# A change to a kernel

A Trainium2 kernel in Tile for eight cores. Each change is traced through the code before it is run; then its result is given, and at the end why.

## The inputs

The reference program's inputs, by name, type and shape, before any split over the cores:

~~~text
x: bfloat16 [32, 128, 64, 64]
L0_conv_kernels: bfloat16 [4, 128, 128, 3, 3]
L0_conv_fc_w: bfloat16 [4, 128]
L0_conv_fc_b: bfloat16 [4]
L1_attn_w_down: bfloat16 [16, 128]
L1_attn_b_down: bfloat16 [16]
L1_attn_in_proj_w: bfloat16 [48, 16]
L1_attn_in_proj_b: bfloat16 [48]
L1_attn_out_proj_w: bfloat16 [16, 16]
L1_attn_out_proj_b: bfloat16 [16]
L1_attn_w_up: bfloat16 [128, 16]
L1_attn_b_up: bfloat16 [128]
L1_attn_gate: bfloat16 [1]
L1_attn_ln_gamma: bfloat16 [128]
L1_attn_ln_beta: bfloat16 [128]
L1_ffn_W: bfloat16 [128, 128]
L1_ffn_V: bfloat16 [128, 128]
L1_ffn_gamma: bfloat16 [128]
L1_ffn_beta: bfloat16 [128]
~~~

## The kernel

This version passes the check below. Parts that the changes do not touch are left out, as marked.

~~~python
import numpy as np
import ml_dtypes
from concourse import mybir, bass
from concourse.libnrt import (
    PhysicalAddress,
    get_dma_mask_from_physical,
    logical_to_physical_core_id,
)
F32 = mybir.dt.float32
BF = mybir.dt.bfloat16
ACTF = mybir.ActivationFunctionType
ALU = mybir.AluOpType
NB, T = 4, 4096
WARM = 6
L = 32
NC_ = T // L
def input_shard_spec():
    return {"x": (("core_a", "core_b", "hbm"), None, None, None)}
def _consts():
    p = np.arange(128)
    ident = np.eye(128)
    cen = np.eye(128) - 1.0 / 128
# ... lines 23 to 25 left out
    par, h = p // 64, (p // 16) % 4
# ... lines 27 to 52 left out
def kernel(tc, ins, outs):
    nc = tc.nc
    out = outs[0]
    V, S, G, PE = nc.vector, nc.scalar, nc.gpsimd, nc.tensor
# ... lines 57 to 59 left out
    xbd = [nc.dram_tensor(f"xbd{b}", [4160, 16], BF) for b in range(NB)]
    sgd = [nc.dram_tensor(f"sgd{b}", [1, 4608], BF) for b in range(NB)]
    r2d = [nc.dram_tensor(f"r2d{b}", [64, 72], BF) for b in range(NB)]
    r3d = [nc.dram_tensor(f"r3d{b}", [64, 72], BF) for b in range(NB)]
    rx = nc.dram_tensor("rx", [8, NB, 128, T], BF)
    def mm(o, l, r, start=True, stop=True, **kw):
        return PE.matmul(o, lhsT=l, rhs=r, start=start, stop=stop, **kw)
    with tc.sbuf_pool(name="cst", bufs=1) as cp, tc.sbuf_pool(name="big", bufs=1) as bp:
        xt = [bp.tile([128, T], BF, name=f"xt{b}") for b in range(NB)]
        Z = bp.tile([128, NB, 32 + T], BF, name="Z")
# ... lines 70 to 74 left out
        cb = cp.tile([128, cbn.shape[1]], BF, name="cb")
        cf = cp.tile([128, cfn.shape[1]], F32, name="cf")
# ... lines 77 to 86 left out
        def load(name, shape, src, q=None):
            t = cp.tile(shape, BF, name=name)
            (q or G).dma_start(out=t[:], in_=src)
            return t
        kern = cp.tile([128, 4, 1152], BF, name="kern")
# ... lines 92 to 94 left out
        with nc.allow_non_contiguous_dma(reason="tiny weights"):
# ... lines 96 to 101 left out
            qk4 = cp.tile([4, 2, 4, 16], BF, name="qk4")
# ... lines 103 to 120 left out
        WA = cp.tile([128, 17], BF, name="WA")
        WUPr = cp.tile([128, 4, 128], BF, name="WUPr")
        WTL = cp.tile([128, 128], BF, name="WTL")
        MBD = cp.tile([128, 4, 128], BF, name="MBD")
        WV = cp.tile([128, 8, 21], BF, name="WV")
        wtT = cp.tile([128, 128], BF, name="wtT")
        wt = cp.tile([128, 128], F32, name="wt")
        vT = cp.tile([128, 128], BF, name="vT")
        sg = cp.tile([128, 1], F32, name="sg")
        shalf = cp.tile([128, 1], F32, name="shalf")
        epsc = cp.tile([128, 1], F32, name="epsc")
        V.memset(epsc[:], 1e-5)
        zrow = cp.tile([64, 16], BF, name="zrow")
# ... lines 134 to 136 left out
        zs = cp.tile([1, 512], BF, name="zs")
# ... lines 138 to 141 left out
        with tc.psum_pool(name="pst", bufs=2) as pp, tc.sbuf_pool(name="st", bufs=1) as sp:
            wdT = sp.tile([128, 16], BF, name="wdT")
            p = pp.tile([128, 128], F32, name="ps")
            mm(p[:, 0:16], wdn[:], ident[0:16, 0:16])
            V.tensor_copy(wdT[:], p[:, 0:16])
            p = pp.tile([128, 128], F32, name="ps")
# ... lines 148 to 154 left out
            wupTP = sp.tile([16, 128], BF, name="wupTP")
            p = pp.tile([128, 128], F32, name="ps")
            mm(p[0:16, :], wupn[:], cen)
            V.tensor_copy(wupTP[:], p[0:16, :])
            opx = sp.tile([16, 4, 32], BF, name="opx")
            V.memset(opx[:], 0.0)
            V.tensor_copy(opx[:, :, 0:16], opw[:].unsqueeze(1).to_broadcast([16, 4, 16]))
            p = pp.tile([128, 128], F32, name="ps")
            mm(p[0:16, 0:1], opwT[:], ip16b(sp, V, ipb))
            ovec = sp.tile([16, 1], BF, name="ovec")
            V.tensor_tensor(ovec[:], p[0:16, 0:1], opb[:], ALU.add)
            V.tensor_copy(opx[:, :, 16:17], ovec[:].unsqueeze(1).to_broadcast([16, 4, 1]))
            bupx = sp.tile([128, 4, 32], BF, name="bupx")
            V.memset(bupx[:], 0.0)
            V.tensor_copy(bupx[:, :, 16:17], bup[:].unsqueeze(1).to_broadcast([128, 4, 1]))
            p = pp.tile([128, 128], F32, name="ps")
# ... lines 171 to 174 left out
            p = pp.tile([128, 128], F32, name="ps")
            mm(p[:], bupx[:].rearrange("p a b -> p (a b)"), cen)
            V.tensor_scalar(WTL[:], p[:], sg[:, 0:1], rm[:, 3:4], ALU.mult, ALU.mult)
            qkR = sp.tile([4, 2, 4, 8, 16], BF, name="qkR")
# ... lines 179 to 181 left out
            for h in range(4):
                p = pp.tile([128, 128], F32, name="ps")
# ... lines 184 to 189 left out
            ipR = sp.tile([16, 2, 8, 16], BF, name="ipR")
            for s_ in range(2):
                V.tensor_copy(ipR[:, s_], ip16[:, 1 + s_].unsqueeze(1).to_broadcast([16, 8, 16]))
            bq = sp.tile([16, 5], BF, name="bq")
            V.tensor_scalar(bq[:], hm[0:16, :], ipb[:, 0:1], None, ALU.mult)
            p = pp.tile([128, 128], F32, name="ps")
            mm(p[:, 0:16], ipR[:, 1].rearrange("p a b -> p (a b)"), ident[0:16, 0:16])
            mm(p[:, 16:21], ipR[:, 0].rearrange("p a b -> p (a b)"), bq[:])
            V.tensor_tensor(
                WV[:], p[:, 0:21].unsqueeze(1).to_broadcast([128, 8, 21]),
                wvm.rearrange("p (a b) -> p a b", a=8), ALU.mult,
            )
            wT = sp.tile([128, 128], BF, name="wT")
            p = pp.tile([128, 128], F32, name="ps")
            mm(p[:], ffw[:], ident)
            V.tensor_copy(wT[:], p[:])
            p = pp.tile([128, 128], F32, name="ps")
            mm(p[:], cen, wT[:])
            V.tensor_copy(wtT[:], p[:])
            p = pp.tile([128, 128], F32, name="ps")
            mm(p[:], wT[:], cen)
            V.tensor_copy(wt[:], p[:])
            p = pp.tile([128, 128], F32, name="ps")
            mm(p[:], ffv[:], ident)
            V.tensor_copy(vT[:], p[:])
        bnst = cp.tile([128, NB * 8, 6], F32, name="bnst")
        from contextlib import ExitStack
        with ExitStack() as st:
# ... lines 218 to 220 left out
            ep = st.enter_context(tc.sbuf_pool(name="ep", bufs=6))
            pc = st.enter_context(tc.psum_pool(name="pc", bufs=1))
            psS = st.enter_context(tc.psum_pool(name="psS", bufs=2))
            psO = st.enter_context(tc.psum_pool(name="psO", bufs=1))
            psM = st.enter_context(tc.psum_pool(name="psM", bufs=2))
            NV = 3
            gps = [wk1.tile([128, 66 * 66 + 4], BF, name=f"gp{i}") for i in range(2)]
            SBS = [wk1.tile([128, 2, 1008], BF, name=f"SB{i}") for i in range(2)]
            VTs = [wk1.tile([128, 8, 4, 32], BF, name=f"VT{i}") for i in range(NV)]
            VRs = [wk1.tile([128, 8, 32], BF, name=f"VR{i}") for i in range(NV)]
# ... lines 231 to 235 left out
                G.memset(t_[:], 1.0)
            for t_ in VTs + VRs:
                G.memset(t_[:], 0.0)
            def conv_stage(b):
                x_ = xt[b]
                stt = wk.tile([128, 8, 6], F32, name="gst")
                for i in range(8):
                    V.bn_stats(stt[:, i, :], x_[:, 512 * i : 512 * i + 512])
                mv = wk.tile([128, 2], F32, name="mv")
                V.bn_aggr(mv[:], stt[:])
                mq = wk.tile([128, 2], F32, name="mq")
                V.tensor_copy(mq[:, 0:1], mv[:, 0:1])
                V.scalar_tensor_tensor(mq[:, 1:2], mv[:, 0:1], mv[:, 0:1], mv[:, 1:2], ALU.mult, ALU.add)
                p = psM.tile([128, 512], F32, name="pm")
                mm(p[:, 0:2], ga, mq[:])
                gs = wk.tile([128, 2], F32, name="gs")
                V.tensor_copy(gs[:], p[:, 0:2])
                sm = wk.tile([128, 8], F32, name="sm")
                V.tensor_scalar(sm[:, 0:1], gs[:, 0:1], gs[:, 0:1], -1.0, ALU.mult, ALU.mult)
                V.tensor_tensor(sm[:, 0:1], sm[:, 0:1], gs[:, 1:2], ALU.add)
                S.activation(sm[:, 1:2], sm[:, 0:1], ACTF.Ln, bias=epsc[:, 0:1])
                S.activation(sm[:, 2:3], sm[:, 1:2], ACTF.Exp, scale=-0.5)
                V.tensor_scalar(sm[:, 6:7], gs[:, 0:1], sm[:, 2:3], -1.0, ALU.mult, ALU.mult)
                g_ = gps[b % 2]
                gv = g_[:, 66 : 66 + 64 * 66].rearrange("p (h w) -> p h w", w=66)[:, :, 2:66]
                xv = x_[:].rearrange("p (h w) -> p h w", w=64)
                for q in range(4):
                    eng = V if b == 0 else G
                    eng.tensor_scalar(
                        gv[:, 16 * q : 16 * q + 16], xv[:, 16 * q : 16 * q + 16],
                        sm[:, 2:3], sm[:, 6:7], ALU.mult, ALU.add,
                    )
                V.tensor_scalar(sm[:, 3:4], mv[:, 0:1], gs[:, 0:1], sm[:, 2:3], ALU.subtract, ALU.mult)
                pb = wk.tile([128, 128], BF, name="pb")
                V.tensor_scalar(pb[:], sm[:, 3:4].to_broadcast([128, 128]), 1.0, None, ALU.mult)
                mm(p[:, 4:8], pb[:], fcw[:])
                cz = wk.tile([128, 12], F32, name="cz")
                V.tensor_tensor(cz[:, 0:4], p[:, 4:8], fcb[:], ALU.add)
                S.activation(cz[:, 4:8], cz[:, 0:4], ACTF.Exp, scale=-1.0)
                V.tensor_scalar(cz[:, 4:8], cz[:, 4:8], 1.0, None, ALU.add)
                V.reciprocal(cz[:, 4:8], cz[:, 4:8])
                V.tensor_reduce(sm[:, 4:5], cz[:, 4:8], mybir.AxisListType.X, ALU.max)
                V.tensor_scalar(cz[:, 4:8], cz[:, 4:8], sm[:, 4:5], None, ALU.subtract)
                S.activation(cz[:, 8:12], cz[:, 4:8], ACTF.Exp)
                V.tensor_reduce(sm[:, 5:6], cz[:, 8:12], mybir.AxisListType.X, ALU.add)
                V.reciprocal(sm[:, 5:6], sm[:, 5:6])
                V.tensor_scalar(cz[:, 8:12], cz[:, 8:12], sm[:, 5:6], None, ALU.mult)
                ck = wk.tile([128, 4, 128], BF, name="ck")
                for k in range(4):
                    V.tensor_scalar(ck[:, k, :], ident, cz[:, 8 + k : 9 + k], None, ALU.mult)
                wd = wk.tile([128, 9, 128], BF, name="wd")
                kv = kern[:].rearrange("p k (i t) -> p k i t", t=9)
                for grp in ((0, 4), (4, 8), (8, 9)):
                    p = psM.tile([128, 512], F32, name="pm")
                    for ti, tap in enumerate(range(*grp)):
                        for k in range(4):
                            mm(p[:, 128 * ti : 128 * ti + 128], kv[:, k, :, tap], ck[:, k, :], k == 0, k == 3)
                    n = grp[1] - grp[0]
                    V.tensor_copy(wd[:, grp[0] : grp[1], :].rearrange("p a b -> p (a b)"), p[:, 0 : 128 * n])
                for blk in range(8):
                    p = pc.tile([128, 512], F32, name="pconv")
                    for tap in range(9):
                        di, dj = tap // 3, tap % 3
                        o = (8 * blk + di) * 66 + 1 + dj
                        mm(
                            p[:],
                            wd[:, tap, :],
                            g_[:, o : o + 8 * 66].rearrange("p (h w) -> p h w", w=66)[:, :, 0:64],
                            tap == 0, tap == 8,
                        )
                    V.tensor_tensor(x_[:, 512 * blk : 512 * blk + 512], p[:], x_[:, 512 * blk : 512 * blk + 512], ALU.add)
            def batch_tiles(b):
                o = K()
                o.fp = wk.tile([128, 1008], BF, name="fp")
                o.fe = wk.tile([128, 1008], BF, name="fe")
                o.fo = wk.tile([128, 1008], BF, name="fo")
                o.fpr = wk.tile([128, 7, 8, 16], BF, name="fpr")
                o.sb = SBS[b % 2]
                o.sg2 = wk.tile([16, 4, 72], F32, name="sg2")
                o.ot = {}
                o.vs = None
                return o
            def ln1_chunk(b, o, k0, k1, w0, w1):
                x_ = xt[b]
                n = k1 - k0
                sq = wk.tile([128, 1280], BF, name="sq")
                G.tensor_tensor(sq[:, 0 : 128 * n], x_[:, 128 * k0 : 128 * k1], x_[:, 128 * k0 : 128 * k1], ALU.mult)
                p = psM.tile([128, 512], F32, name="pm")
                for i in range(n):
                    tk = 128 * (k0 + i)
                    mm(p[:, 18 * i : 18 * i + 17], x_[:, tk : tk + 128], WA[:])
                    mm(p[:, 18 * i + 17 : 18 * i + 18], sq[:, 128 * i : 128 * i + 128], onec)
                A = wk.tile([128, 10, 18], F32, name="A")
                V.tensor_copy(A[:, 0:n].rearrange("p i c -> p (i c)"), p[:, 0 : 18 * n])
                vr = wk.tile([128, 10], F32, name="vr")
                V.tensor_tensor(vr[:, 0:n], A[:, 0:n, 16], A[:, 0:n, 16], ALU.mult)
                V.tensor_tensor(vr[:, 0:n], A[:, 0:n, 17], vr[:, 0:n], ALU.subtract)
                lv = wk.tile([128, 10], F32, name="lv")
                S.activation(lv[:, 0:n], vr[:, 0:n], ACTF.Ln, bias=epsc[:, 0:1])
                rho = wk.tile([128, 10], F32, name="rho")
                S.activation(rho[:, 0:n], lv[:, 0:n], ACTF.Exp, scale=-0.5)
                sig = wk.tile([128, 10], BF, name="sig")
                S.activation(sig[:, 0:n], lv[:, 0:n], ACTF.Exp, scale=0.5)
                XB = wk.tile([128, 10, 16], BF, name="XB")
                V.tensor_tensor(A[:, 0:n, 0:16], A[:, 0:n, 0:16], rho[:, 0:n].unsqueeze(2).to_broadcast([128, n, 16]), ALU.mult)
                V.tensor_tensor(XB[:, 0:n], A[:, 0:n, 0:16], bdn[:].unsqueeze(1).to_broadcast([128, n, 16]), ALU.add)
                nc.sync.dma_start(
                    out=xbd[b][128 * k0 : 128 * k1, :].rearrange("(k p) d -> p k d", p=128), in_=XB[:, 0:n]
                )
                p = psM.tile([128, 512], F32, name="pm")
                mm(p[0:n, 0:128], sig[:, 0:n], ident)
                sgt = wk.tile([10, 128], BF, name="sgt")
                V.tensor_copy(sgt[0:n], p[0:n, 0:128])
                nc.sync.dma_start(out=sgd[b][0, 128 * k0 : 128 * k1].rearrange("(k p) -> k p", p=128), in_=sgt[0:n])
                nw = w1 - w0
                cs = slice(144 * w0, 144 * w1)
                for s_ in range(8):
                    t0 = 576 * w0 + 72 * s_
                    src = xbd[b][t0 : t0 + 144, :].rearrange("(m j) d -> j m d", j=16)
                    for w in range(w0, w1):
                        t0 = 576 * w + 72 * s_
                        nc.sync.dma_start(
                            out=o.fp[16 * s_ : 16 * s_ + 16, 144 * w : 144 * w + 144].rearrange("p (m d) -> p m d", d=16),
                            in_=xbd[b][t0 : t0 + 144, :].rearrange("(m j) d -> j m d", j=16),
                        )
                for r in range(4):
                    for par in range(2):
                        for w in range(w0, w1):
                            t0 = 576 * w + 144 * r + 72 * par
                            nc.sync.dma_start(
                                out=o.sb[32 * r : 32 * r + 17, par, 144 * w : 144 * w + 144],
                                in_=sgd[b][:, t0 : t0 + 144].to_broadcast([17, 144]),
                            )
                V.tensor_scalar(o.fe[:, cs], o.fp[:, cs], pm[:, 0:1], None, ALU.mult)
                V.tensor_scalar(o.fo[:, cs], o.fp[:, cs], pm[:, 1:2], None, ALU.mult)
                G.tensor_copy(
                    o.fpr[:, w0:w1],
                    o.fp[:, cs].rearrange("p (w c) -> p w c", c=144)[:, :, 128:144].unsqueeze(2).to_broadcast([128, nw, 8, 16]),
                )
            def sg_rows(b, o):
                sgr = wk.tile([16, 4, 72], BF, name="sgr")
                nc.sync.dma_start(out=sgr[:], in_=sgd[b][0, :].rearrange("(g k c) -> k g c", k=16, c=72))
                V.scalar_tensor_tensor(o.sg2[:], sgr[:], 1e-5, sgr[:], ALU.mult, ALU.mult)
            ROUNDS = [[(0, 0), (0, 1), (1, 0)], [(1, 1), (2, 0), (2, 1)], [(3, 0), (3, 1), None]]
            cnt = [0]
            def attn_step(b, o, w):
                c0 = 144 * w
                vi = cnt[0] % NV
                cnt[0] += 1
                VT, VR = VTs[vi], VRs[vi]
                fp, fe, fo = o.fp, o.fe, o.fo
                pg = psM.tile([128, 512], F32, name="pm")
                for h in range(4):
                    mm(pg[:, 128 * h : 128 * h + 128], MBD[:, h, :], fp[:, c0 : c0 + 128])
                Gs = wk3.tile([128, 4, 128], BF, name="Gs")
                if cnt[0] % 2:
                    V.tensor_copy(Gs[:].rearrange("p a b -> p (a b)"), pg[:])
                else:
                    S.copy(Gs[:].rearrange("p a b -> p (a b)"), pg[:])
                pv = psM.tile([128, 512], F32, name="pm")
                wvf = WV[:].rearrange("p a b -> p (a b)")
                for h in range(4):
                    mm(pv[:, 336 + 16 * h : 352 + 16 * h], MBD[:, h, :], fp[:, c0 + 128 : c0 + 144])
                mm(pv[:, 0:168], fp[:, c0 : c0 + 128], wvf)
                mm(pv[:, 168:336], o.fpr[:, w].rearrange("p a b -> p (a b)"), wvf)
                GsR = wk3.tile([128, 64], BF, name="GsR")
                V.tensor_copy(GsR[:], pv[:, 336:400])
                pvv = pv[:, 0:336].rearrange("p (m s c) -> p m s c", m=2, c=21)
                ee = wk3.tile([128, 2, 8, 5], BF, name="ee")
                S.activation(ee[:].rearrange("p m s c -> p (m s) c"), pv[:, 0:336].rearrange("p (a c) -> p a c", c=21)[:, :, 16:21], ACTF.Exp)
                VTf = VT[:].rearrange("p s h c -> p s (h c)")
                G.tensor_copy(VTf[:, :, 17:128:33], ee[:, 0, :, 1:5])
                G.tensor_copy(VT[:, :, 0, 16], ee[:, 0, :, 0])
                G.tensor_tensor(VR[:, :, 16:21], ee[:, 1], remm.rearrange("p (s c) -> p s c", c=5), ALU.mult)
                for h in range(4):
                    V.tensor_tensor(
                        VT[:, :, h, 4 * h : 4 * h + 4], pvv[:, 0, :, 4 * h : 4 * h + 4],
                        ee[:, 0, :, 1 + h : 2 + h].to_broadcast([128, 8, 4]), ALU.mult,
                    )
                V.tensor_tensor(
                    VR[:, :, 0:16].rearrange("p s (h c) -> p s h c", c=4),
                    pvv[:, 1, :, 0:16].rearrange("p s (h c) -> p s h c", c=4),
                    VR[:, :, 17:21].unsqueeze(3).to_broadcast([128, 8, 4, 4]), ALU.mult,
                )
                po = psO.tile([128, 512], F32, name="po")
                for rd, items in enumerate(ROUNDS):
                    es = []
                    for half in range(2):
                        ps = psS.tile([128, 2, 512], F32, name="ps")
                        for k, it in enumerate(items):
                            for i in range(2):
                                r = 2 * half + i
                                rs = slice(32 * r, 32 * r + 32)
                                me = fe[rs, c0 : c0 + 144].rearrange("p (t d) -> p d t", d=16)
                                mo = fo[rs, c0 : c0 + 144].rearrange("p (t d) -> p d t", d=16)
                                if it is not None:
                                    h, par = it
                                    mm(ps[:, i, 144 * k : 144 * k + 144], Gs[rs, h, :], mo if par else me)
                                else:
                                    lw = GsR[rs, :]
                                    mm(ps[0:64, i, 144 * k : 144 * k + 144], lw, me)
                                    mm(ps[64:128, i, 144 * k : 144 * k + 144], lw, mo)
                        e = ep.tile([128, 2, 432], BF, name="e")
                        S.activation(e[:], ps[:, :, 0:432], ACTF.Exp)
                        es.append(e)
                    for k, it in enumerate(items):
                        for r in range(4):
                            o_ = po[32 * r : 32 * r + 32, :]
                            ev = es[r // 2][:, r % 2, 144 * k : 144 * k + 144]
                            first = rd == 0 and k == 0
                            if it is not None:
                                h, par = it
                                mm(o_[:, 144 * par : 144 * par + 144], VT[:, 2 * r + par, h, :], ev, first, False, skip_group_check=True)
                            else:
                                for par in range(2):
                                    mm(o_[:, 144 * par : 144 * par + 144], VR[:, 2 * r + par, :], ev, False, par == 1, skip_group_check=True)
                OTs = wk.tile([128, 2, 144], BF, name="OTs")
                V.tensor_tensor(OTs[:], po[:, 0:288].rearrange("p (q c) -> p q c", q=2), o.sb[:, :, c0 : c0 + 144], ALU.mult)
                pd = psM.tile([128, 512], F32, name="pm")
                OTf = OTs[:].rearrange("p q c -> p (q c)")
                mm(pd[:, 0:288], dsel, OTf)
                ld = wk.tile([128, 288], F32, name="ld")
                S.activation(ld[:], pd[:, 0:288], ACTF.Ln)
                RB = wk.tile([128, 288], BF, name="RB")
                S.activation(RB[:], ld[:], ACTF.Exp, scale=-1.0)
                OT = wk3.tile([128, 2, 144], BF, name="OT")
                V.tensor_tensor(OT[:].rearrange("p q c -> p (q c)"), OTf, RB[:], ALU.mult)
                if w == 0:
                    V.tensor_scalar(OT[0:32, 0, 0:72], OT[0:32, 0, 0:72], 2.0, None, ALU.mult)
                if w == 6:
                    V.tensor_scalar(OT[96:128, 0, 72:144], OT[96:128, 0, 72:144], 2.0, None, ALU.mult)
                o.ot[w] = OT
            def up_step(b, o, w, vs, off):
                x_ = xt[b]
                for i in range(2):
                    T0 = 576 * w + 288 * i
                    p = psM.tile([128, 512], F32, name="pm")
                    tail = w == 6 and i == 1
                    n = 352 if tail else 288
                    ot = o.ot[w]
                    pcs = [(ot, 0, 2 * i, 0, 0, 144), (ot, 0, 2 * i + 1, 0, 144, 144), (ot, 1, 2 * i, 0, 72, 144)]
                    if not (w == 6 and i == 1):
                        pcs.append((ot, 1, 2 * i + 1, 0, 216, 72))
                    if i == 1:
                        pcs.append((ot, 1, 1, 72, 0, 72))
                    elif w > 0:
                        pcs.append((o.ot[w - 1], 1, 3, 72, 0, 72))
                    mm(p[:, 0:n], cen, x_[:, T0 : T0 + n], True, False, skip_group_check=True)
                    for k, (t_, par, r, c, d, ln) in enumerate(pcs):
                        mm(p[:, d : d + ln], WUPr[:, r, :], t_[:, par, c : c + ln], False, k == len(pcs) - 1 and not tail, skip_group_check=True)
                    if tail:
                        mm(p[:, 288:352], WTL[:], ot[:, 1, 72:136], False, True, skip_group_check=True)
                    V.tensor_copy(vs[:, off + 288 * i : off + 288 * i + n], p[:, 0:n])
            def rows(T0, n):
                k = 0
                while n > 0:
                    yield k, T0 + 72 * k, min(72, n)
                    n -= 72
                    k += 1
            def ln_group(b, o, g, vs):
                x_ = xt[b]
                T0 = 1152 * g
                n = 640 if g == 3 else 1152
                nr = 9 if g == 3 else 16
                ts = slice(T0, T0 + n)
                sq = wk.tile([128, 1152], BF, name="sq2")
                V.tensor_tensor(sq[:, 0:n], vs[:, 0:n], vs[:, 0:n], ALU.mult)
                p = psM.tile([128, 512], F32, name="pm")
                for k, t, ln in rows(0, n):
                    mm(p[0:32, 0:ln], ej[:, 31 - k : 63 - k], sq[:, t : t + ln], k == 0, k == nr - 1, skip_group_check=True)
                e1 = wk.tile([16, 72], F32, name="e1")
                V.tensor_tensor(e1[0:nr], p[0:nr, 0:72], o.sg2[0:nr, g, :], ALU.add)
                S.activation(e1[0:nr], e1[0:nr], ACTF.Ln)
                r2 = wk.tile([16, 72], BF, name="r2")
                S.activation(r2[0:nr], e1[0:nr], ACTF.Exp, scale=-0.5)
                nc.sync.dma_start(out=r2d[b][16 * g : 16 * g + nr, :], in_=r2[0:nr])
                rb = wk.tile([128, 1152], BF, name="rb")
                nc.sync.dma_start(
                    out=rb[:, 0:n], in_=r2d[b][16 * g : 16 * g + 16, :].rearrange("k p -> (k p)").unsqueeze(0)[:, 0:n].to_broadcast([128, n])
                )
                V.tensor_tensor(vs[:, 0:n], vs[:, 0:n], rb[:, 0:n], ALU.mult)
                V.tensor_scalar(vs[:, 0:n], vs[:, 0:n], lng[:, 0:1], lnb[:, 0:1], ALU.mult, ALU.add)
                G.tensor_tensor(x_[:, ts], x_[:, ts], vs[:, 0:n], ALU.add)
                sq = wk.tile([128, 1152], BF, name="sq3")
                G.tensor_tensor(sq[:, 0:n], x_[:, ts], x_[:, ts], ALU.mult)
                p = psM.tile([128, 512], F32, name="pm")
                for k, t, ln in rows(0, n):
                    mm(p[0:32, 0:ln], ej[:, 31 - k : 63 - k], x_[:, T0 + t : T0 + t + ln], k == 0, False, skip_group_check=True)
                for k, t, ln in rows(0, n):
                    mm(p[0:32, 72 : 72 + ln], ej[:, 31 - k : 63 - k], sq[:, t : t + ln], False, k == nr - 1, skip_group_check=True)
                e2 = wk.tile([16, 144], F32, name="e2")
                V.tensor_copy(e2[0:nr], p[0:nr, 0:144])
                V.tensor_tensor(e2[0:nr, 0:72], e2[0:nr, 0:72], e2[0:nr, 0:72], ALU.mult)
                V.tensor_tensor(e2[0:nr, 0:72], e2[0:nr, 72:144], e2[0:nr, 0:72], ALU.subtract)
                S.activation(e2[0:nr, 0:72], e2[0:nr, 0:72], ACTF.Ln, bias=epsc[0:nr, 0:1])
                r3 = wk.tile([16, 72], BF, name="r3")
                S.activation(r3[0:nr], e2[0:nr, 0:72], ACTF.Exp, scale=-0.5)
                nc.sync.dma_start(out=r3d[b][16 * g : 16 * g + nr, :], in_=r3[0:nr])
                rb = wk.tile([128, 1152], BF, name="rb3")
                nc.sync.dma_start(
                    out=rb[:, 0:n], in_=r3d[b][16 * g : 16 * g + 16, :].rearrange("k p -> (k p)").unsqueeze(0)[:, 0:n].to_broadcast([128, n])
                )
                V.tensor_tensor(Z[:, b, 32 + T0 : 32 + T0 + n], x_[:, ts], rb[:, 0:n], ALU.mult)
                for q in range(2 * g, 2 * g + 2):
                    p = psM.tile([128, 512], F32, name="pm")
                    mm(p[:], wtT[:], Z[:, b, 32 + 512 * q : 32 + 512 * q + 512])
                    V.bn_stats(bnst[:, 8 * b + q, :], p[:])
            CH0 = [(0, 6, 0, 1), (6, 10, 1, 2), (10, 15, 2, 3), (15, 19, 3, 4), (19, 24, 4, 5), (24, 28, 5, 6), (28, 32, 6, 7)]
            CH = [(0, 10, 0, 2), (10, 19, 2, 4), (19, 28, 4, 6), (28, 32, 6, 7)]
            ob = {}
            def prep(b):
                conv_stage(b)
                ob[b] = batch_tiles(b)
                for c in CH0 if b == 0 else CH:
                    ln1_chunk(b, ob[b], *c)
                sg_rows(b, ob[b])
            prep(0)
            for b in range(NB):
                o = ob[b]
                for g in range(4):
                    ws = range(2 * g, min(2 * g + 2, 7))
                    vs = wk.tile([128, 1152], BF, name="vs")
                    for w in ws:
                        attn_step(b, o, w)
                        up_step(b, o, w, vs, 576 * (w - 2 * g))
                        if w == 1 and b + 1 < NB:
                            prep(b + 1)
                    ln_group(b, o, g, vs)
        mvb = cp.tile([128, 2], F32, name="mvb")
        V.bn_aggr(mvb[:], bnst[:])
        mine = cp.tile([128, 2], F32, name="mine")
        V.tensor_copy(mine[:, 0:1], mvb[:, 0:1])
        V.scalar_tensor_tensor(mine[:, 1:2], mvb[:, 0:1], mvb[:, 0:1], mvb[:, 1:2], ALU.mult, ALU.add)
        every = cp.tile([128, 8, 2], F32, name="every")
        with tc.collective(replica_groups=[list(range(8))], shared_outs=[every[:]], sems=1) as cc:
# ... lines 571 to 573 left out
        tot = cp.tile([128, 2], F32, name="tot")
        V.tensor_reduce(tot[:], every[:].rearrange("p r f -> p f r"), mybir.AxisListType.X, ALU.add)
        V.tensor_scalar(tot[:], tot[:], 0.125, None, ALU.mult)
        bnv = cp.tile([128, 4], F32, name="bnv")
        V.tensor_scalar(bnv[:, 0:1], tot[:, 0:1], tot[:, 0:1], -1.0, ALU.mult, ALU.mult)
        V.tensor_tensor(bnv[:, 0:1], bnv[:, 0:1], tot[:, 1:2], ALU.add)
        S.activation(bnv[:, 1:2], bnv[:, 0:1], ACTF.Ln, bias=epsc[:, 0:1])
        S.activation(bnv[:, 1:2], bnv[:, 1:2], ACTF.Exp, scale=-0.5)
        V.tensor_tensor(bnv[:, 1:2], bnv[:, 1:2], bng[:], ALU.mult)
        V.tensor_scalar(bnv[:, 2:3], tot[:, 0:1], bnv[:, 1:2], -1.0, ALU.mult, ALU.mult)
        V.tensor_tensor(bnv[:, 2:3], bnv[:, 2:3], bnb[:], ALU.add)
        wsb = cp.tile([128, 128], BF, name="wsb")
        V.tensor_scalar(wsb[:], wt[:], bnv[:, 1:2], None, ALU.mult)
        wsT = cp.tile([128, 128], BF, name="wsT")
        with tc.sbuf_pool(name="yp", bufs=1) as yp, tc.sbuf_pool(name="yw", bufs=2) as yw, tc.psum_pool(
            name="psY", bufs=2
        ) as psY:
            p = psY.tile([128, 512], F32, name="pw")
            mm(p[:, 0:128], wsb[:], ident)
            V.tensor_copy(wsT[:], p[:, 0:128])
            Y = yp.tile([128, NB, T], BF, name="Y")
# ... lines 595 to 597 left out
            for grp in range(2):
                y0 = yw.tile([128, 2, NC_], BF, name=f"yw{grp}")
                V.memset(y0[:], 0.5)
                prev[grp] = y0[:]
            for l in range(-WARM, L):
                for grp in range(2):
                    bs = slice(2 * grp, 2 * grp + 2)
                    p = psY.tile([128, 2, NC_], F32, name=f"py{grp}")
# ... lines 606 to 610 left out
                    else:
                        y0 = yw.tile([128, 2, NC_], BF, name=f"yw{grp}")
# ... lines 613 to 646 left out
def ip16b(sp, V, ipb):
    t = sp.tile([16, 1], BF, name="bv")
    V.tensor_copy(t[:], ipb[:, 2:3])
    return t[:]
~~~

## The check

Each version is built for the chip and then run in the instruction-level simulator with its race detector on. The run must end, and the outputs must be finite and agree with the reference within bounds. A version can fail by a data race, a semaphore race, a deadlock, NaN or inf, wrong values, a read of memory that it has not written, or a refusal by the build. The simulator fills memory that was never written with NaN and refuses most reads of bytes that still belong to an earlier tile. Tile gives a tile its slot at its first write; tiles of one tag take their slots in the order in which the code first writes them, while other ready work may be reordered; a deadlock over slots is found when the kernel is built.

## Change 1, to the kernel above

~~~diff
--- before.py
+++ after.py
@@ -236,11 +236,16 @@
                 G.memset(t_[:], 1.0)
             for t_ in VTs + VRs:
                 G.memset(t_[:], 0.0)
-            def conv_stage(b):
+            CV = {}
+            def conv_stats(b):
                 x_ = xt[b]
                 stt = wk.tile([128, 8, 6], F32, name="gst")
                 for i in range(8):
                     V.bn_stats(stt[:, i, :], x_[:, 512 * i : 512 * i + 512])
+                CV[b] = stt
+            def conv_prep(b):
+                x_ = xt[b]
+                stt = CV[b]
                 mv = wk.tile([128, 2], F32, name="mv")
                 V.bn_aggr(mv[:], stt[:])
                 mq = wk.tile([128, 2], F32, name="mq")
@@ -292,18 +297,21 @@
                             mm(p[:, 128 * ti : 128 * ti + 128], kv[:, k, :, tap], ck[:, k, :], k == 0, k == 3)
                     n = grp[1] - grp[0]
                     V.tensor_copy(wd[:, grp[0] : grp[1], :].rearrange("p a b -> p (a b)"), p[:, 0 : 128 * n])
-                for blk in range(8):
-                    p = pc.tile([128, 512], F32, name="pconv")
-                    for tap in range(9):
-                        di, dj = tap // 3, tap % 3
-                        o = (8 * blk + di) * 66 + 1 + dj
-                        mm(
-                            p[:],
-                            wd[:, tap, :],
-                            g_[:, o : o + 8 * 66].rearrange("p (h w) -> p h w", w=66)[:, :, 0:64],
-                            tap == 0, tap == 8,
-                        )
-                    V.tensor_tensor(x_[:, 512 * blk : 512 * blk + 512], p[:], x_[:, 512 * blk : 512 * blk + 512], ALU.add)
+                CV[b] = (g_, wd)
+            def conv_blk(b, blk):
+                x_ = xt[b]
+                g_, wd = CV[b]
+                p = pc.tile([128, 512], F32, name="pconv")
+                for tap in range(9):
+                    di, dj = tap // 3, tap % 3
+                    o = (8 * blk + di) * 66 + 1 + dj
+                    mm(
+                        p[:],
+                        wd[:, tap, :],
+                        g_[:, o : o + 8 * 66].rearrange("p (h w) -> p h w", w=66)[:, :, 0:64],
+                        tap == 0, tap == 8,
+                    )
+                V.tensor_tensor(x_[:, 512 * blk : 512 * blk + 512], p[:], x_[:, 512 * blk : 512 * blk + 512], ALU.add)
             def batch_tiles(b):
                 o = K()
                 o.fp = wk.tile([128, 1008], BF, name="fp")
@@ -312,8 +320,7 @@
                 o.fpr = wk.tile([128, 7, 8, 16], BF, name="fpr")
                 o.sb = SBS[b % 2]
                 o.sg2 = wk.tile([16, 4, 72], F32, name="sg2")
-                o.ot = {}
-                o.vs = None
+                o.ot, o.kv, o.es, o.vs, o.ln = {}, {}, {}, {}, {}
                 return o
             def ln1_chunk(b, o, k0, k1, w0, w1):
                 x_ = xt[b]
@@ -350,8 +357,6 @@
                 nw = w1 - w0
                 cs = slice(144 * w0, 144 * w1)
                 for s_ in range(8):
-                    t0 = 576 * w0 + 72 * s_
-                    src = xbd[b][t0 : t0 + 144, :].rearrange("(m j) d -> j m d", j=16)
                     for w in range(w0, w1):
                         t0 = 576 * w + 72 * s_
                         nc.sync.dma_start(
@@ -360,12 +365,11 @@
                         )
                 for r in range(4):
                     for par in range(2):
-                        for w in range(w0, w1):
-                            t0 = 576 * w + 144 * r + 72 * par
-                            nc.sync.dma_start(
-                                out=o.sb[32 * r : 32 * r + 17, par, 144 * w : 144 * w + 144],
-                                in_=sgd[b][:, t0 : t0 + 144].to_broadcast([17, 144]),
-                            )
+                        t0 = 576 * w0 + 144 * r + 72 * par
+                        nc.sync.dma_start(
+                            out=o.sb[32 * r : 32 * r + 17, par, cs].rearrange("p (w c) -> p w c", c=144),
+                            in_=sgd[b][:, t0 : t0 + 576 * nw].rearrange("o (w c) -> o w c", c=576)[:, :, 0:144].to_broadcast([17, nw, 144]),
+                        )
                 V.tensor_scalar(o.fe[:, cs], o.fp[:, cs], pm[:, 0:1], None, ALU.mult)
                 V.tensor_scalar(o.fo[:, cs], o.fp[:, cs], pm[:, 1:2], None, ALU.mult)
                 G.tensor_copy(
@@ -378,12 +382,12 @@
                 V.scalar_tensor_tensor(o.sg2[:], sgr[:], 1e-5, sgr[:], ALU.mult, ALU.mult)
             ROUNDS = [[(0, 0), (0, 1), (1, 0)], [(1, 1), (2, 0), (2, 1)], [(3, 0), (3, 1), None]]
             cnt = [0]
-            def attn_step(b, o, w):
+            def kv_step(b, o, w):
                 c0 = 144 * w
                 vi = cnt[0] % NV
                 cnt[0] += 1
                 VT, VR = VTs[vi], VRs[vi]
-                fp, fe, fo = o.fp, o.fe, o.fo
+                fp = o.fp
                 pg = psM.tile([128, 512], F32, name="pm")
                 for h in range(4):
                     mm(pg[:, 128 * h : 128 * h + 128], MBD[:, h, :], fp[:, c0 : c0 + 128])
@@ -417,8 +421,13 @@
                     pvv[:, 1, :, 0:16].rearrange("p s (h c) -> p s h c", c=4),
                     VR[:, :, 17:21].unsqueeze(3).to_broadcast([128, 8, 4, 4]), ALU.mult,
                 )
-                po = psO.tile([128, 512], F32, name="po")
-                for rd, items in enumerate(ROUNDS):
+                o.kv[w] = (Gs, GsR, VT, VR)
+            def s_round(b, o, w, rd):
+                c0 = 144 * w
+                Gs, GsR, VT, VR = o.kv[w]
+                fe, fo = o.fe, o.fo
+                items = ROUNDS[rd]
+                if 1:
                     es = []
                     for half in range(2):
                         ps = psS.tile([128, 2, 512], F32, name="ps")
@@ -438,6 +447,15 @@
                         e = ep.tile([128, 2, 432], BF, name="e")
                         S.activation(e[:], ps[:, :, 0:432], ACTF.Exp)
                         es.append(e)
+                o.es[w, rd] = es
+            def av_round(b, o, w, rd):
+                Gs, GsR, VT, VR = o.kv[w]
+                items = ROUNDS[rd]
+                es = o.es.pop((w, rd))
+                if rd == 0:
+                    o.po = psO.tile([128, 512], F32, name="po")
+                po = o.po
+                if 1:
                     for k, it in enumerate(items):
                         for r in range(4):
                             o_ = po[32 * r : 32 * r + 32, :]
@@ -449,11 +467,17 @@
                             else:
                                 for par in range(2):
                                     mm(o_[:, 144 * par : 144 * par + 144], VR[:, 2 * r + par, :], ev, False, par == 1, skip_group_check=True)
+            def ot_a(b, o, w):
+                c0 = 144 * w
+                po = o.po
                 OTs = wk.tile([128, 2, 144], BF, name="OTs")
                 V.tensor_tensor(OTs[:], po[:, 0:288].rearrange("p (q c) -> p q c", q=2), o.sb[:, :, c0 : c0 + 144], ALU.mult)
                 pd = psM.tile([128, 512], F32, name="pm")
                 OTf = OTs[:].rearrange("p q c -> p (q c)")
                 mm(pd[:, 0:288], dsel, OTf)
+                o.pd = (pd, OTf)
+            def ot_b(b, o, w):
+                pd, OTf = o.pd
                 ld = wk.tile([128, 288], F32, name="ld")
                 S.activation(ld[:], pd[:, 0:288], ACTF.Ln)
                 RB = wk.tile([128, 288], BF, name="RB")
@@ -465,8 +489,12 @@
                 if w == 6:
                     V.tensor_scalar(OT[96:128, 0, 72:144], OT[96:128, 0, 72:144], 2.0, None, ALU.mult)
                 o.ot[w] = OT
-            def up_step(b, o, w, vs, off):
-                x_ = xt[b]
+            def up_step(b, o, w):
+                x_ = xt[b]
+                g, off = w // 2, 576 * (w % 2)
+                if w % 2 == 0:
+                    o.vs[g] = wk.tile([128, 1152], BF, name="vs")
+                vs = o.vs[g]
                 for i in range(2):
                     T0 = 576 * w + 288 * i
                     p = psM.tile([128, 512], F32, name="pm")
@@ -492,12 +520,13 @@
                     yield k, T0 + 72 * k, min(72, n)
                     n -= 72
                     k += 1
-            def ln_group(b, o, g, vs):
+            def ln_b(b, o, g):
                 x_ = xt[b]
                 T0 = 1152 * g
                 n = 640 if g == 3 else 1152
                 nr = 9 if g == 3 else 16
                 ts = slice(T0, T0 + n)
+                vs = o.vs[g]
                 sq = wk.tile([128, 1152], BF, name="sq2")
                 V.tensor_tensor(sq[:, 0:n], vs[:, 0:n], vs[:, 0:n], ALU.mult)
                 p = psM.tile([128, 512], F32, name="pm")
@@ -513,11 +542,29 @@
                 nc.sync.dma_start(
                     out=rb[:, 0:n], in_=r2d[b][16 * g : 16 * g + 16, :].rearrange("k p -> (k p)").unsqueeze(0)[:, 0:n].to_broadcast([128, n])
                 )
+                o.ln[g] = rb
+            def ln_c(b, o, g):
+                x_ = xt[b]
+                T0 = 1152 * g
+                n = 640 if g == 3 else 1152
+                nr = 9 if g == 3 else 16
+                ts = slice(T0, T0 + n)
+                vs = o.vs[g]
+                rb = o.ln[g]
                 V.tensor_tensor(vs[:, 0:n], vs[:, 0:n], rb[:, 0:n], ALU.mult)
                 V.tensor_scalar(vs[:, 0:n], vs[:, 0:n], lng[:, 0:1], lnb[:, 0:1], ALU.mult, ALU.add)
                 G.tensor_tensor(x_[:, ts], x_[:, ts], vs[:, 0:n], ALU.add)
                 sq = wk.tile([128, 1152], BF, name="sq3")
                 G.tensor_tensor(sq[:, 0:n], x_[:, ts], x_[:, ts], ALU.mult)
+                o.ln[g] = sq
+            def ln_d(b, o, g):
+                x_ = xt[b]
+                T0 = 1152 * g
+                n = 640 if g == 3 else 1152
+                nr = 9 if g == 3 else 16
+                ts = slice(T0, T0 + n)
+                vs = o.vs[g]
+                sq = o.ln[g]
                 p = psM.tile([128, 512], F32, name="pm")
                 for k, t, ln in rows(0, n):
                     mm(p[0:32, 0:ln], ej[:, 31 - k : 63 - k], x_[:, T0 + t : T0 + t + ln], k == 0, False, skip_group_check=True)
@@ -535,6 +582,15 @@
                 nc.sync.dma_start(
                     out=rb[:, 0:n], in_=r3d[b][16 * g : 16 * g + 16, :].rearrange("k p -> (k p)").unsqueeze(0)[:, 0:n].to_broadcast([128, n])
                 )
+                o.ln[g] = rb
+            def ln_e(b, o, g):
+                x_ = xt[b]
+                T0 = 1152 * g
+                n = 640 if g == 3 else 1152
+                nr = 9 if g == 3 else 16
+                ts = slice(T0, T0 + n)
+                vs = o.vs[g]
+                rb = o.ln[g]
                 V.tensor_tensor(Z[:, b, 32 + T0 : 32 + T0 + n], x_[:, ts], rb[:, 0:n], ALU.mult)
                 for q in range(2 * g, 2 * g + 2):
                     p = psM.tile([128, 512], F32, name="pm")
@@ -543,24 +599,74 @@
             CH0 = [(0, 6, 0, 1), (6, 10, 1, 2), (10, 15, 2, 3), (15, 19, 3, 4), (19, 24, 4, 5), (24, 28, 5, 6), (28, 32, 6, 7)]
             CH = [(0, 10, 0, 2), (10, 19, 2, 4), (19, 28, 4, 6), (28, 32, 6, 7)]
             ob = {}
-            def prep(b):
-                conv_stage(b)
-                ob[b] = batch_tiles(b)
-                for c in CH0 if b == 0 else CH:
-                    ln1_chunk(b, ob[b], *c)
-                sg_rows(b, ob[b])
-            prep(0)
             for b in range(NB):
-                o = ob[b]
+                ob[b] = K()
+            bg = {}
+            def at(n, f, *a):
+                bg.setdefault(n, []).append((f, a))
+            def start_batch(b):
+                conv_prep(b)
+                ob[b].__dict__.update(batch_tiles(b).__dict__)
+            conv_stats(0)
+            start_batch(0)
+            for k in range(2):
+                conv_blk(0, k)
+            ln1_chunk(0, ob[0], *CH0[0])
+            conv_blk(0, 2)
+            ln1_chunk(0, ob[0], *CH0[1])
+            for k in range(2, 7):
+                at(k - 2, conv_blk, 0, k + 1)
+                at(k - 2, ln1_chunk, 0, ob[0], *CH0[k])
+            at(5, sg_rows, 0, ob[0])
+            for b in range(1, NB):
+                n0 = 7 * (b - 1)
+                at(n0 + (1 if b == 1 else 0), conv_stats, b)
+                at(n0 + (1 if b == 1 else 0), start_batch, b)
+                if b == 1:
+                    plan = {2: [0, 1], 3: [2, 3, "c0"], 4: [4, "c1"], 5: [5, 6], 6: ["c2", 7], 7: ["c3"]}
+                else:
+                    plan = {1: [0], 2: [1, 2], 3: ["c0", 3], 4: [4, 5], 5: ["c1", 6], 6: ["c2", 7], 7: ["c3"]}
+                for w, l in plan.items():
+                    for it in l:
+                        if isinstance(it, int):
+                            at(n0 + w, conv_blk, b, it)
+                        else:
+                            at(n0 + w, ln1_chunk, b, ob[b], *CH[int(it[1])])
+                at(n0 + 7, sg_rows, b, ob[b])
+            for b in range(NB):
                 for g in range(4):
-                    ws = range(2 * g, min(2 * g + 2, 7))
-                    vs = wk.tile([128, 1152], BF, name="vs")
-                    for w in ws:
-                        attn_step(b, o, w)
-                        up_step(b, o, w, vs, 576 * (w - 2 * g))
-                        if w == 1 and b + 1 < NB:
-                            prep(b + 1)
-                    ln_group(b, o, g, vs)
+                    n1 = 7 * b + min(2 * g + 2, 7)
+                    at(n1, ln_b, b, ob[b], g)
+                    at(n1 + 1, ln_c, b, ob[b], g)
+                    at(n1 + 2, ln_d, b, ob[b], g)
+                    at(n1 + 3, ln_e, b, ob[b], g)
+            kv_step(0, ob[0], 0)
+            NS = 7 * NB
+            for n in range(NS + 4):
+                cur = (n // 7, ob[n // 7], n % 7) if n < NS else None
+                prv = ((n - 1) // 7, ob[(n - 1) // 7], (n - 1) % 7) if 0 < n <= NS else None
+                nxt = ((n + 1) // 7, ob[(n + 1) // 7], (n + 1) % 7) if n + 1 < NS else None
+                if cur:
+                    s_round(*cur, 0)
+                if prv:
+                    av_round(*prv, 2)
+                    ot_a(*prv)
+                if cur:
+                    s_round(*cur, 1)
+                if prv:
+                    ot_b(*prv)
+                if cur:
+                    av_round(*cur, 0)
+                if nxt:
+                    kv_step(*nxt)
+                if cur:
+                    s_round(*cur, 2)
+                    av_round(*cur, 1)
+                if prv:
+                    up_step(*prv)
+                for f, a in bg.pop(n, []):
+                    f(*a)
+            assert not bg
         mvb = cp.tile([128, 2], F32, name="mvb")
         V.bn_aggr(mvb[:], bnst[:])
         mine = cp.tile([128, 2], F32, name="mine")
~~~

### Trace

1. Hunks in the diff's order.
 - `conv_stage` becomes `conv_stats`, `conv_prep` and `conv_blk`, joined by the dict `CV`. Tags gst, pm, wd and pconv are touched.
 - `batch_tiles`: `o.ot, o.kv, o.es, o.vs, o.ln` are now all dicts.
 - `ln1_chunk`: an unused `src` goes, and the `o.sb` loads become one DMA per (r, par) over `nw` windows.
 - `attn_step` becomes `kv_step`, `s_round`, `av_round`, `ot_a` and `ot_b`. Tags Gs, GsR, ps, e, po and pm are touched.
 - `up_step` takes its `vs` tile itself, from `o.vs[g]`.
 - `ln_group` becomes `ln_b`, `ln_c`, `ln_d` and `ln_e`, which pass rb, sq3 and rb3 through `o.ln[g]`.
 - The driver becomes a software pipeline over n = 0..31 with background lists `bg[n]`.

2. `CV`. `conv_stats(b)` stores `stt`. `conv_prep(b)` reads it, then stores `(g_, wd)`. `conv_blk` unpacks that pair. For b = 1, stats and `start_batch` are both added at n = 1 in that order, and the first `conv_blk` at n = 2. For b = 2 they are at n = 7, with blocks from n = 8. Every `CV` read finds the right kind of value.

3. The new sb DMA. Does its slice leave `sgd` ([1, 4608])? The largest start is w0 = 6, r = 3, par = 1: 3456 + 432 + 72 = 3960, and 3960 + 576 = 4536, inside. For (w0, nw) = (0, 2), r = 3, par = 1, the columns taken are 504..647 and 1080..1223. Chunk (0, 10) has written sgd 0..1279, so all are present. Source shape [17, nw, 144] matches the destination `o.sb[..., cs]` split with c = 144, and the partitions stay in dim 0. The operand is legal.

4. Conv blocks against ln1 chunks. Batch 0: blocks 0 and 1 (tokens to 1024) precede CH0[0] (768). Block 2 (1536) precedes CH0[1] (1280). Then for k = 2..6, block k+1 precedes CH0[k]: 2048 against 1920 at k = 2, 3072 against 3072 at k = 4, 4096 against 4096 at k = 6. Batch 1: c0 needs 1280 (blocks 0-3 done), c1 needs 2432 (block 4 gives 2560), c2 needs 3584 (block 6 gives 3584), c3 follows block 7. Batches 2 and 3: c0 follows block 2, c1 block 5, c2 block 6. Each read of `x_` follows its residual add.

5. Chunks against `kv_step`, which for step n+1 runs in trip n before `bg[n]`. In batch 0, w = 1 is prepared before the loop. w = 2 comes from `bg[0]` and is read in trip 1. w = 6 comes from `bg[4]` and is read in trip 5. For b = 2 (n0 = 7), w = 0 is read in trip 13, and c0 ran at n = 10. fp, fe, fo and fpr are written in time.

6. po with one slot. Trip n runs `av_round(*prv, 2)` and `ot_a(*prv)` before `av_round(*cur, 0)` replaces `o.po`. The last read of the old tile precedes the first write of the new one, so no cycle over psO. For e: two tiles of prv round 2 and two of cur round 0 live together, then at most four again, under 6. VT/VR with NV = 3: trip n writes index (n+1) % 3 after prv's round 2 has been issued, and cur still holds n % 3.

7. pm with two slots. `pd` lives from `ot_a` to `ot_b`, and only `s_round(*cur, 1)` lies between, which uses psS. In `kv_step`, pg and pv are both consumed inside. No pm tile is held across a background call.

8. vs: do two live tiles fit in wk? wk's bufs line is left out. The passing code likely has two, since in it `prep(b + 1)` writes fp of the next batch while the current fp is still to be read. In trip 2g+3, `up_step` writes vs[g+1], and `ln_c(g)` then reads vs[g]. That is two, and vs[g-1] was last read by its own `ln_c` in trip 2g+1. At the short group, vs[3] starts in trip 7, `ln_c(2)` runs in trip 7, and the next batch's vs starts in trip 8. Two slots suffice.

9. `o.ln[g]`: `ln_b` stores rb, and `ln_c` reads it one trip later and stores sq. `ln_d` reads that and stores the rb3 tile, and `ln_e` reads it. Keys are per batch object and per g, so nothing is overwritten early.

10. `o.sg2`: who writes it before `ln_b` reads it? The only writer is `sg_rows`: `V.scalar_tensor_tensor(o.sg2[:], sgr[:], 1e-5, sgr[:], ALU.mult, ALU.mult)`. The reader is `V.tensor_tensor(e1[0:nr], p[0:nr, 0:72], o.sg2[0:nr, g, :], ALU.add)` in `ln_b`.
 For b >= 1: `at(n0 + 7, sg_rows, b, ob[b])` is n = 7b, and `ln_b(b, ., 0)` is n = 7b + 2. Written first.
 For b = 0: `at(5, sg_rows, 0, ob[0])`. The reader has `n1 = 7 * b + min(2 * g + 2, 7)`, so g = 0 gives n1 = 2, g = 1 gives 4, g = 2 gives 6.

11. Could anything earlier fill batch 0's sg2? The start-up calls are `conv_stats(0)`, `start_batch(0)`, conv blocks 0 to 2, two ln1 chunks and `kv_step(0, ob[0], 0)`. `batch_tiles` only creates the tile with `wk.tile([16, 4, 72], F32, name="sg2")`, with no memset. `bg[0]` to `bg[4]` hold block and chunk calls for batch 0, work for batch 1 (stats, start, blocks, c0, c1), and the ln calls. None writes `ob[0].sg2`. In the old code `prep(0)` ended with `sg_rows` before any `ln_group`, and that order is gone for batch 0.

12. Could the scheduler move the write ahead? The read in trip 2 is traced before the write of trip 5. Dependencies follow traced order, so the later write stands as a write after a read. It cannot become the source of the earlier read. At that read the tile has had no write at all, hence no slot with data of its own: the bytes are never written, or another tile's. Trip 4 repeats it for g = 1. With NaN in those bytes, e1 would carry NaN through Ln into r2, but the unwritten read itself comes first.

13. Remaining places. `assert not bg`: the last entries are at 7·3 + 7 + 3 = 31 = NS + 3, inside range(32). x regions: `ln_c(0, 0)` at n = 3 changes tokens 0..1151, while the batch 0 chunks left at n = 3 and 4 read from 3072 on.

14. Weighing. Space, slot order, PSUM use and the new DMA hold up. The one fault is certain on every schedule: `ln_b` of batch 0, groups 0 and 1, takes `o.sg2` in trips 2 and 4, three trips and one trip before `sg_rows(0)` writes it. The expected failure is a read of never-written memory, possibly already reported while building, with NaN as its consequence if it were let through.

Verdict before the run: it reads memory that it has not written, or goes out of bounds (chance of passing: 3 in 100).

### Result

The version read memory that it had not written, or went out of bounds.

~~~text
concourse.bass_interp.WorkerFailure: Worker process crashed during simulation: 1 (exit code 1), 2 (exit code 1), 3 (exit code 1), 4 (exit code 1), 5 (exit code 1), 6 (exit code 1), 7 (exit code 1), 8 (exit code 1)
Worker 1 raised RuntimeError: Attempt to read data for sbuf tensor sg2_417 (id: 80) accessed memory that's uninitialized
(The other workers' errors are in this exception's `raised`, and on stderr.)
~~~

## Trying a fix

Steps 10 and 11 found this. The message's `sg2_417` is batch 0's `o.sg2`, written only by `at(5, sg_rows, 0, ob[0])`. One row load per group, in trips 1 to 4, follows its sgd chunks and precedes `ln_b` in trips 2, 4, 6 and 7.

~~~diff
--- before.py
+++ after.py
@@ -377,8 +377,8 @@
                     o.fp[:, cs].rearrange("p (w c) -> p w c", c=144)[:, :, 128:144].unsqueeze(2).to_broadcast([128, nw, 8, 16]),
                 )
-            def sg_rows(b, o):
+            def sg_rows(b, o, g0=0, g1=4):
                 sgr = wk.tile([16, 4, 72], BF, name="sgr")
-                nc.sync.dma_start(out=sgr[:], in_=sgd[b][0, :].rearrange("(g k c) -> k g c", k=16, c=72))
-                V.scalar_tensor_tensor(o.sg2[:], sgr[:], 1e-5, sgr[:], ALU.mult, ALU.mult)
+                nc.sync.dma_start(out=sgr[:, g0:g1], in_=sgd[b][0, :].rearrange("(g k c) -> k g c", k=16, c=72)[:, g0:g1])
+                V.scalar_tensor_tensor(o.sg2[:, g0:g1], sgr[:, g0:g1], 1e-5, sgr[:, g0:g1], ALU.mult, ALU.mult)
             ROUNDS = [[(0, 0), (0, 1), (1, 0)], [(1, 1), (2, 0), (2, 1)], [(3, 0), (3, 1), None]]
             cnt = [0]
@@ -618,5 +618,6 @@
                 at(k - 2, conv_blk, 0, k + 1)
                 at(k - 2, ln1_chunk, 0, ob[0], *CH0[k])
-            at(5, sg_rows, 0, ob[0])
+            for g in range(4):
+                at(g + 1, sg_rows, 0, ob[0], g, g + 1)
             for b in range(1, NB):
                 n0 = 7 * (b - 1)
~~~

Group 0 needs sgd below 1152, with 1280 written before the loop; group 1 needs 2304, with 2432 from trip 1; group 2 needs 3456, with 3584 from trip 3; group 3 follows the last chunk in trip 4. No tile size grows. Columns past 4096 are likely filled in left-out lines, as the full load already needed. A later fault of the pipeline could still have been hidden, but its orders count out. Chance of passing: 86 in 100.

The patched version passed the check.

The run confirms that four row loads in trips 1 to 4 put each group's write of batch 0 before its read; the patched version was not run on a chip. The patch cures the fault and keeps the pipeline. It gives up batch 0's single row load for four smaller ones. Group 0 could also be loaded before the loop, after `ln1_chunk(0, ob[0], *CH0[1])`. That left-out lines fill the columns past 4096 was a guess.

## Why change 1 failed

The rule comes from the check and the message: a version can fail by a read of memory that was never written, as `ln_b`'s read of `o.sg2` did here, and a write traced later cannot supply an earlier read. Before the change, `prep(0)` ended with `sg_rows` ahead of any `ln_group`.

The order is just as wrong for a chip (not run): by the code, whatever bytes lie there would be added to `p` in `e1` for groups 0 and 1 of batch 0.

The trace in hindsight. Steps 10 and 11 decided it, and both hold on a recount.

The result settles two doubts that were left open. Step 12's "never written, or another tile's" is settled as uninitialized. Step 14's "possibly already reported while building" is settled too: the build finished and the simulation raised the error.

Step 8 rests on the left-out line that gives the `wk` pool its bufs, and infers two slots from the passing code. The count itself stays unseen. But a deadlock over slots is found at the build, and the failing version's build finished, so its `vs` order fits the pool. The patched version keeps the same `vs` order and passed.

To carry over. When straight-line code is spread over numbered trips of a software pipeline, write down for each tile the trip of every read and of the write that fills the part which is read, separately for the first batch, whose schedule may differ from the later ones.
